# A change to a kernel

A Trainium2 kernel in Tile. Each change is traced through the code before it is run; then its result is given, and at the end why.

## The kernel

This version passes the check below.

~~~python
from contextlib import ExitStack
import concourse.bass as bass
import concourse.tile as tile
from concourse import mybir
from concourse._compat import with_exitstack
from concourse.masks import make_identity
F32 = mybir.dt.float32
AF = mybir.ActivationFunctionType
ALU = mybir.AluOpType
AX = mybir.AxisListType
PSUM = bass.MemoryType.PSUM
DRAM = bass.MemoryType.DRAM
P = 128
EPS = 1e-5
SLOPE = 0.01
BIG = 1e16
FMAX = 3.4028234663852886e38
@with_exitstack
def kernel_body(
    ctx: ExitStack,
    tc: tile.TileContext,
    x: bass.AP,
    adj: bass.AP,
    w0: bass.AP,
    b0: bass.AP,
    src_proj: bass.AP,
    trg_proj: bass.AP,
    wks: bass.AP,
    wqs: bass.AP,
    wvs: bass.AP,
    wo: bass.AP,
    out: bass.AP,
):
    nc = tc.nc
    N, DM = x.shape
    H, D = src_proj.shape[1:]
    HD = H * D
    NB = N // P
    KC = DM // P
    HC = HD // P
    HG = H // 2
    GW = HG * D
    RPT = P // H
    assert DM == 512 and HD == 512 and N % 2048 == 0
    const = ctx.enter_context(tc.tile_pool(name="const", bufs=1))
    dram = ctx.enter_context(tc.tile_pool(name="dram", bufs=1, space=DRAM))
    ident = const.tile([P, P], F32, name="ident")
    make_identity(nc, ident)
    eps = const.tile([P, 1], F32, name="eps")
    nc.gpsimd.memset(eps, EPS)
    d1_d = dram.tile([P, NB, HD], F32, name="d1_d")
    trg_d = dram.tile([NB * H, P], F32, name="trg_d")
    x1_d = dram.tile([N, DM], F32, name="x1_d")
    q_d = dram.tile([P, HC, N], F32, name="q_d")
    def normed(pool, xt):
        stats = pool.tile([P, 6], F32, name="stats")
        nc.vector.bn_stats(stats, xt)
        mv = pool.tile([P, 2], F32, name="mv")
        nc.vector.bn_aggr(mv, stats)
        rstd = pool.tile([P, 1], F32, name="rstd")
        nc.scalar.activation(rstd, mv[:, 1:2], AF.Sqrt, bias=eps)
        nc.vector.reciprocal(rstd, rstd)
        hn = pool.tile([P, DM], F32, name="hn")
        nc.vector.tensor_scalar(hn, xt, mv[:, 0:1], rstd, ALU.subtract, ALU.mult)
        return hn
    l0 = ExitStack()
    keep = l0.enter_context(tc.tile_pool(name="l0keep", bufs=1))
    src = keep.tile([P, NB, H], F32, name="src")
    with tc.tile_pool(name="p0c", bufs=1) as pc, tc.tile_pool(name="p0", bufs=3) as pw, tc.tile_pool(
        name="p0t", bufs=3, space=PSUM
    ) as pst, tc.tile_pool(name="p0m", bufs=3, space=PSUM) as psm:
        wn = pc.tile([P, HC, DM], F32, name="wn")
        nc.sync.dma_start(wn, w0.rearrange("(c p) i -> p c i", p=P))
        bb = pc.tile([P, HD], F32, name="bb")
        nc.sync.dma_start(bb, b0.partition_broadcast(P))
        proj = pc.tile([P, 2, HD], F32, name="proj")
        nc.sync.dma_start(proj[:, 0, :], src_proj.rearrange("x h d -> (x h d)").partition_broadcast(P))
        nc.sync.dma_start(proj[:, 1, :], trg_proj.rearrange("x h d -> (x h d)").partition_broadcast(P))
        trg = pc.tile([P, NB, H], F32, name="trg")
        wt = pc.tile([P, KC, HD], F32, name="wt")
        for kc in range(KC):
            tp = pst.tile([P, 512], F32, tag="tp", name="wtp")
            for c in range(HC):
                nc.tensor.transpose(tp[:, bass.ts(c, P)], wn[:, c, bass.ts(kc, P)], ident)
            nc.vector.tensor_copy(wt[:, kc, :], tp)
        for rb in range(NB):
            xt = pw.tile([P, DM], F32, name="xt")
            nc.sync.dma_start(xt, x[bass.ts(rb, P), :])
            hn = normed(pw, xt)
            tp = pst.tile([P, 512], F32, tag="tp", name="htp")
            for kc in range(KC):
                nc.tensor.transpose(tp[:, bass.ts(kc, P)], hn[:, bass.ts(kc, P)], ident)
            hT = pw.tile([P, DM], F32, name="hT")
            nc.scalar.activation(hT, tp, AF.Relu)
            mp = psm.tile([P, HD], F32, name="mp")
            for kc in range(KC):
                nc.tensor.matmul(
                    mp, lhsT=hT[:, bass.ts(kc, P)], rhs=wt[:, kc, :],
                    start=(kc == 0), stop=(kc == KC - 1),
                )
            d1 = pw.tile([P, HD], F32, name="d1")
            nc.vector.tensor_add(d1, mp, bb)
            nc.sync.dma_start(d1_d[:, rb, :], d1)
            pr = pw.tile([P, 2, HD], F32, name="pr")
            for s in range(2):
                nc.gpsimd.tensor_mul(pr[:, s, :], d1, proj[:, s, :])
            for s, dst in ((0, src), (1, trg)):
                nc.vector.tensor_reduce(
                    dst[:, rb, :], pr[:, s, :].rearrange("p (h d) -> p h d", d=D), AX.X, ALU.add
                )
        trg_rows = trg.rearrange("p rb h -> p (rb h)")
        for k in range(NB // RPT):
            tp = pst.tile([P, 512], F32, tag="tp", name="ttp")
            nc.tensor.transpose(tp[:, :P], trg_rows[:, bass.ts(k, P)], ident)
            tt = pw.tile([P, P], F32, name="tt")
            nc.vector.tensor_copy(tt, tp[:, :P])
            nc.sync.dma_start(trg_d[bass.ts(k, P), :], tt)
    HALF = N // 2
    with tc.tile_pool(name="a0k", bufs=1) as pk, tc.tile_pool(name="a0a", bufs=4) as pa, tc.tile_pool(
        name="a0t", bufs=5
    ) as pt, tc.tile_pool(name="a0p", bufs=3) as pp, tc.tile_pool(name="a0s", bufs=3) as psb, tc.tile_pool(
        name="a0tr", bufs=3, space=PSUM
    ) as ptr, tc.tile_pool(name="a0o", bufs=2, space=PSUM) as po:
        def scores0(trg_b, adj_rows, src_col):
            ts_, nm2, sm2 = [], psb.tile([P, 2], F32, name="nm2"), psb.tile([P, 2], F32, name="sm2")
            for f in range(2):
                t = pt.tile([P, HALF], F32, name="t")
                nc.scalar.activation(t, trg_b[:, bass.ts(f, HALF)], AF.Identity, bias=src_col)
                nc.vector.scalar_tensor_tensor(t, t, SLOPE, t, ALU.mult, ALU.max)
                nc.vector.tensor_tensor_reduce(
                    out=t, in0=t, in1=adj_rows[f], scale=-1.0, scalar=FMAX,
                    op0=ALU.add, op1=ALU.min, accum_out=nm2[:, f : f + 1],
                )
                ts_.append(t)
            nm = psb.tile([P, 1], F32, name="nm")
            nc.vector.tensor_reduce(nm, nm2, AX.X, ALU.min)
            for f in range(2):
                nc.scalar.activation(
                    ts_[f], ts_[f], AF.Exp, bias=nm, scale=-1.0, accum_out=sm2[:, f : f + 1]
                )
            return ts_, sm2
        def gather0(g, rb, hh, xt, v, ts_, sm2):
            o = po.tile([P, D], F32, name="o")
            nq = N // 1024
            for q in range(nq):
                tr = ptr.tile([P, 1024], F32, name="tr")
                per = nq // 2
                for j in range(8):
                    nc.tensor.transpose(
                        tr[:, bass.ts(j, P)],
                        ts_[q // per][:, bass.ds((q % per) * 1024 + j * P, P)], ident,
                    )
                pT = pp.tile([P, 1024], F32, name="pT")
                if q % 4 == 3:
                    nc.vector.tensor_copy(pT, tr)
                else:
                    nc.scalar.copy(pT, tr)
                for j in range(8):
                    mb = q * 8 + j
                    nc.tensor.matmul(
                        o, lhsT=pT[:, bass.ts(j, P)], rhs=v[:, mb, bass.ts(hh, D)],
                        start=(mb == 0), stop=(mb == NB - 1),
                    )
            den = psb.tile([P, 1], F32, name="den")
            nc.vector.tensor_reduce(den, sm2, AX.X, ALU.add)
            nc.vector.reciprocal(den, den)
            cols = xt[:, bass.ts(hh, D)]
            nc.vector.scalar_tensor_tensor(cols, o, den, cols, ALU.mult, ALU.add)
            if hh == HG - 1:
                nc.sync.dma_start(x1_d[bass.ts(rb, P), bass.ts(g, GW)], xt)
        pending = None
        for g in range(2):
            trg_b = []
            v = pk.tile([P, NB, GW], F32, name="v")
            for hh in range(HG):
                tb = pk.tile([P, N], F32, tag=f"tb{hh}", name=f"tb{hh}")
                nc.sync.dma_start(
                    tb.rearrange("p (rb n) -> p rb n", n=P),
                    trg_d.rearrange("(rb h) n -> h rb n", h=H)[g * HG + hh].partition_broadcast(P),
                )
                trg_b.append(tb)
            nc.sync.dma_start(v, d1_d[:, :, bass.ts(g, GW)])
            for rb in range(NB):
                halves = []
                for f in range(2):
                    a = pa.tile([P, HALF], F32, name="a")
                    nc.sync.dma_start(a, adj[bass.ts(rb, P), bass.ts(f, HALF)])
                    halves.append(a)
                xt = psb.tile([P, GW], F32, name="xt")
                nc.sync.dma_start(xt, x[bass.ts(rb, P), bass.ts(g, GW)])
                for hh in range(HG):
                    ts_, sm2 = scores0(trg_b[hh], halves, src[:, rb, g * HG + hh : g * HG + hh + 1])
                    if pending is not None:
                        gather0(*pending)
                    pending = (g, rb, hh, xt, v, ts_, sm2)
        gather0(*pending)
    l0.close()
    k_d = dram.tile([P, HC, N], F32, name="k_d")
    v_d = dram.tile([P, NB, HD], F32, name="v_d")
    att_d = dram.tile([N, HD], F32, name="att_d")
    with tc.tile_pool(name="p2c", bufs=1) as pc, tc.tile_pool(name="p2", bufs=2) as pw, tc.tile_pool(
        name="p2b", bufs=2
    ) as pb, tc.tile_pool(name="p2t", bufs=3, space=PSUM) as pst, tc.tile_pool(
        name="p2m", bufs=4, space=PSUM
    ) as psm:
        ws = []
        for nm_, w in (("wk", wks), ("wq", wqs), ("wv", wvs)):
            wt = pc.tile([P, KC, HD], F32, name=nm_)
            for h in range(H):
                nc.scalar.dma_start(
                    wt[:, :, bass.ts(h, D)], w[h].rearrange("(kc p) d -> p kc d", p=P)
                )
            ws.append(wt)
        wk, wq, wv = ws
        for nb in range(N // 512):
            hT = pb.tile([P, KC, 512], F32, name="hT")
            for j in range(4):
                rb = nb * 4 + j
                xt = pw.tile([P, DM], F32, name="xt")
                nc.sync.dma_start(xt, x1_d[bass.ts(rb, P), :])
                hn = normed(pw, xt)
                tp = pst.tile([P, KC, P], F32, name="tp")
                for kc in range(KC):
                    nc.tensor.transpose(tp[:, kc, :], hn[:, bass.ts(kc, P)], ident)
                nc.scalar.activation(hT[:, :, bass.ts(j, P)], tp, AF.Relu)
            qs = pb.tile([P, HC, 512], F32, name="qs")
            ks = pb.tile([P, HC, 512], F32, name="ks")
            for c in range(HC):
                for w, kind in ((wk, 0), (wq, 1)):
                    mp = psm.tile([P, 512], F32, tag="mp", name="mp")
                    for kc in range(KC):
                        nc.tensor.matmul(
                            mp, lhsT=w[:, kc, bass.ts(c, P)], rhs=hT[:, kc, :],
                            start=(kc == 0), stop=(kc == KC - 1),
                        )
                    if kind == 0:
                        nc.vector.tensor_copy(ks[:, c, :], mp)
                    else:
                        nc.scalar.mul(qs[:, c, :], mp, -1.0 / D**0.5)
            nc.sync.dma_start(q_d[:, :, bass.ts(nb, 512)], qs)
            nc.sync.dma_start(k_d[:, :, bass.ts(nb, 512)], ks)
            vs = pb.tile([P, 4, HD], F32, name="vs")
            for j in range(4):
                mp = psm.tile([P, 512], F32, tag="mp", name="mpv")
                for kc in range(KC):
                    nc.tensor.matmul(
                        mp, lhsT=hT[:, kc, bass.ts(j, P)], rhs=wv[:, kc, :],
                        start=(kc == 0), stop=(kc == KC - 1),
                    )
                nc.vector.tensor_copy(vs[:, j, :], mp)
            nc.sync.dma_start(v_d[:, bass.ts(nb, 4), :], vs)
    CH = 1024
    NCH = N // CH
    GR = 2
    NG = NB // GR
    STEPS = GR * NCH
    MB = NB // STEPS
    LEAD = STEPS + 1
    PR = 2 * D
    with tc.tile_pool(name="a1w", bufs=1) as pk, tc.tile_pool(name="a1kv", bufs=NCH) as pkv, tc.tile_pool(
        name="a1a", bufs=9
    ) as pa, tc.tile_pool(name="a1t", bufs=24) as pt, tc.tile_pool(name="a1p", bufs=7) as pp, tc.tile_pool(
        name="a1q", bufs=3
    ) as pq, tc.tile_pool(name="a1x", bufs=1) as px, tc.tile_pool(name="a1s", bufs=12) as psb, tc.tile_pool(
        name="a1sc", bufs=3, space=PSUM
    ) as psc, tc.tile_pool(name="a1tr", bufs=4, space=PSUM) as ptr, tc.tile_pool(
        name="a1o", bufs=1, space=PSUM
    ) as po:
        wot = pk.tile([P, HC, DM], F32, name="wot")
        nc.scalar.dma_start(wot, wo.rearrange("h d o -> (h d) o").rearrange("(c p) o -> p c o", p=P))
        class Group:
            def __init__(self, c, g):
                self.c, self.g = c, g
                self.t = {}
                self.nm = {}
                self.pT = {}
        kv = {c: ([], []) for c in range(HC)}
        def load_keys(c, q):
            k = pkv.tile([P, CH], F32, name="kc")
            nc.sync.dma_start(k, k_d[:, c, bass.ts(q, CH)])
            kv[c][0].append(k)
        def load_values(c, q):
            v = pkv.tile([P, CH // P, PR], F32, name="vc")
            nc.sync.dma_start(v, v_d[:, bass.ts(q, CH // P), bass.ts(c, PR)])
            kv[c][1].append(v)
        def load_queries(G):
            G.q = pq.tile([P, GR * P], F32, name="q")
            nc.sync.dma_start(G.q, q_d[:, G.c, bass.ts(G.g, GR * P)])
        def penalty(G, r, q):
            rb = G.g * GR + r
            a = pa.tile([P, CH], F32, name="a")
            nc.sync.dma_start(a, adj[bass.ts(rb, P), bass.ts(q, CH)])
            if rb * P // CH == q:
                diag = a[:, bass.ds(rb * P - q * CH, P)]
                nc.gpsimd.tensor_scalar(diag, diag, 0.0, None, ALU.max)
                nc.vector.tensor_max(diag, diag, ident)
            nc.gpsimd.tensor_scalar(a, a, 0.0, -1.0, ALU.max, ALU.add)
            nc.gpsimd.tensor_scalar(a, a, -BIG, None, ALU.mult)
            return a
        def scores(G, r, q, half):
            if half == 0:
                G.t[r, q] = [pt.tile([P, CH], F32, name="t") for _ in range(2)]
                if q == 0:
                    G.nm[r] = [psb.tile([P, 2 * NCH], F32, name="nm8") for _ in range(2)]
            ks = kv[G.c][0]
            sc = [psc.tile([P, 512], F32, name="sc") for _ in range(2)]
            for h in range(2):
                nc.tensor.matmul(
                    sc[h],
                    lhsT=G.q[h * D : (h + 1) * D, bass.ts(r, P)],
                    rhs=ks[q][h * D : (h + 1) * D, bass.ts(half, 512)],
                    start=True, stop=True,
                )
            return sc
        def masked(G, r, q, half, sc, a):
            for h in range(2):
                cols = bass.ts(half, 512)
                nc.vector.tensor_tensor_reduce(
                    out=G.t[r, q][h][:, cols], in0=sc[h], in1=a[:, cols], scale=1.0, scalar=FMAX,
                    op0=ALU.add, op1=ALU.min, accum_out=G.nm[r][h][:, 2 * q + half : 2 * q + half + 1],
                )
        def smallest(G, r):
            for h in range(2):
                nm = psb.tile([P, 1], F32, name="nm")
                nc.vector.tensor_reduce(nm, G.nm[r][h], AX.X, ALU.min)
                G.nm[r, h] = nm
            if r == 0:
                G.sm = psb.tile([P, GR * 2, NCH], F32, name="sm")
        def exps(G, r, q):
            for h in range(2):
                t = G.t[r, q][h]
                nc.scalar.activation(
                    t, t, AF.Exp, bias=G.nm[r, h], scale=-1.0, accum_out=G.sm[:, r * 2 + h, q : q + 1]
                )
        def turned(G, i):
            trs = []
            for b in range(MB):
                mb = i * MB + b
                q, at = mb * P // CH, mb * P % CH
                tr = ptr.tile([P, 512], F32, tag="tr", name="tr")
                for h in range(2):
                    for r in range(GR):
                        nc.tensor.transpose(
                            tr[:, bass.ts(h * GR + r, P)], G.t[r, q][h][:, bass.ds(at, P)], ident
                        )
                trs.append(tr)
            return trs
        def taken(G, i, trs, b):
            pT = pp.tile([P, 512], F32, name="pT")
            if b == MB - 1:
                nc.vector.tensor_copy(pT, trs[b])
            else:
                nc.scalar.copy(pT, trs[b])
            G.pT[i, b] = pT
        def weighted(G, i):
            vs = kv[G.c][1]
            if i == 0:
                G.o = po.tile([P, GR * P], F32, name="o")
            for b in range(MB):
                mb = i * MB + b
                q, at = mb * P // CH, mb % (CH // P)
                pT = G.pT.pop((i, b))
                for h in range(2):
                    nc.tensor.matmul(
                        G.o[h * D : (h + 1) * D, :],
                        lhsT=vs[q][:, at, bass.ts(h, D)],
                        rhs=pT[:, bass.ts(h, GR * P)],
                        start=(mb == 0), stop=(mb == NB - 1),
                    )
        def finish(G):
            oT = px.tile([P, GR * P], F32, name="oT")
            nc.scalar.copy(oT, G.o)
            den = psb.tile([P, GR * 2], F32, name="den")
            nc.vector.tensor_reduce(den, G.sm, AX.X, ALU.add)
            nc.vector.reciprocal(den, den)
            back = ptr.tile([P, 512], F32, tag="tr", name="back")
            for r in range(GR):
                nc.tensor.transpose(back[:, bass.ts(r, P)], oT[:, bass.ts(r, P)], ident)
            att = px.tile([P, GR * 2, D], F32, name="att")
            nc.vector.tensor_mul(
                att, back[:, : GR * P].rearrange("p (u d) -> p u d", d=D),
                den.unsqueeze(2).to_broadcast([P, GR * 2, D]),
            )
            nc.sync.dma_start(
                att_d[bass.ts(G.g, GR * P), bass.ts(G.c, PR)].rearrange("(r p) d -> p r d", p=P),
                att.rearrange("p (r h) d -> p r (h d)", h=2),
            )
        def project(rb):
            xt = px.tile([P, DM], F32, name="xt")
            nc.sync.dma_start(xt, x1_d[bass.ts(rb, P), :])
            at = px.tile([P, HD], F32, name="at")
            nc.sync.dma_start(at, att_d[bass.ts(rb, P), :])
            tr = ptr.tile([P, 512], F32, tag="tr", name="atr")
            for c in range(HC):
                nc.tensor.transpose(tr[:, bass.ts(c, P)], at[:, bass.ts(c, P)], ident)
            aT = px.tile([P, HD], F32, name="aT")
            nc.scalar.copy(aT, tr)
            o = ptr.tile([P, 512], F32, tag="tr", name="oo")
            for c in range(HC):
                nc.tensor.matmul(
                    o, lhsT=aT[:, bass.ts(c, P)], rhs=wot[:, c, :], start=(c == 0), stop=(c == HC - 1)
                )
            nc.vector.tensor_add(xt, xt, o)
            nc.sync.dma_start(out[bass.ts(rb, P), :], xt)
        groups = [Group(c, g) for c in range(HC) for g in range(NG)]
        with tc.manual_schedule():
            pens = {}
            def prefetch(n):
                if n < len(groups) * STEPS:
                    G, k = groups[n // STEPS], n % STEPS
                    if k == 0:
                        load_queries(G)
                    pens[n] = penalty(G, k // NCH, k % NCH)
            AHEAD = 5
            for q in range(NCH):
                load_keys(0, q)
                load_values(0, q)
            for n in range(AHEAD):
                prefetch(n)
            for s in range(len(groups) * STEPS + LEAD + 1):
                prefetch(s + AHEAD)
                c, at = divmod(s + NCH - 1, NG * STEPS)
                if 0 < c < HC and at < NCH:
                    load_keys(c, at)
                c, at = divmod(s - LEAD - 1 + STEPS - 3, NG * STEPS)
                if 0 < c < HC and at < STEPS and at % 2 == 0:
                    load_values(c, at // 2)
                make = s < len(groups) * STEPS
                if make:
                    G, k = groups[s // STEPS], s % STEPS
                    r, q = k // NCH, k % NCH
                n = s - LEAD
                turn = 0 <= n < len(groups) * STEPS
                if turn:
                    T, i = groups[n // STEPS], n % STEPS
                    trs = turned(T, i)
                if make:
                    sc = scores(G, r, q, 0)
                if turn:
                    for b in range(MB):
                        taken(T, i, trs, b)
                if make:
                    masked(G, r, q, 0, sc, pens[s])
                if n >= 1:
                    W, w = groups[(n - 1) // STEPS], (n - 1) % STEPS
                    weighted(W, w)
                if make:
                    sc = scores(G, r, q, 1)
                    masked(G, r, q, 1, sc, pens.pop(s))
                    if q == NCH - 1:
                        smallest(G, r)
                e = s - NCH
                if 0 <= e < len(groups) * STEPS:
                    exps(groups[e // STEPS], e % STEPS // NCH, e % STEPS % NCH)
                if n >= 1 and w == STEPS - 1:
                    finish(W)
                    if W.c == HC - 1 and W.g > 0:
                        for r in range(GR):
                            project((W.g - 1) * GR + r)
            for r in range(GR):
                project((NG - 1) * GR + r)
_INS = [
    "x", "adj", "L0_gnn_W", "L0_gnn_b", "L0_gnn_src_proj", "L0_gnn_trg_proj",
    "L1_gnn_Wks", "L1_gnn_Wqs", "L1_gnn_Wvs", "L1_gnn_Wo",
]
def kernel(**inputs):
    import numpy as _np
    import concourse.bacc as _bacc
    import concourse.tile as _tile
    from concourse import mybir as _mybir
    from concourse.bass_utils import run_bass_kernel_spmd as _run
    nc = _bacc.Bacc("TRN2", target_bir_lowering=False, num_devices=1)
    arrays, args = {}, []
    for name in _INS:
        a = _np.ascontiguousarray(inputs[name])
        arrays[f"in_{name}_dram"] = a
        args.append(nc.dram_tensor(f"in_{name}_dram", a.shape, _mybir.dt.from_np(a.dtype), kind="ExternalInput").ap())
    shape = tuple(inputs["x"].shape)
    args.append(nc.dram_tensor("out_0_dram", shape, F32, kind="ExternalOutput").ap())
    with _tile.TileContext(nc) as tc:
        kernel_body(tc, *args)
    r = _run(nc, [arrays], core_ids=[0])
    return r.results[0]["out_0_dram"]
~~~

## The check

Each version is built for the chip and then run in the instruction-level simulator with its race detector on. The run must end, and the outputs must be finite and agree with the reference within bounds. A version can fail by a data race, a semaphore race, a deadlock, NaN or inf, wrong values, a read of memory that it has not written, or a refusal by the build. The simulator fills memory that was never written with NaN and refuses most reads of bytes that still belong to an earlier tile. Tile gives a tile its slot at its first write; tiles of one tag take their slots in the order in which the code first writes them, while other ready work may be reordered; a deadlock over slots is found when the kernel is built. The race detector takes semaphore waits and drains, with what follows from them, as order. Queue order serves between TensorE's matmuls and transposes, except in the row-tile case below; on another engine it does not order a compute instruction's write after an earlier compute instruction's read, whatever the distance. It also counts as data races, when nothing orders them, two engines on one PSUM bank and 32-partition quadrant, reads included; two matmuls from different row tiles of one tiling mode into one bank and quadrant; and two Pool instructions in which different Q7 cores both read or both write the same 16 partitions, the cores being counted from each operand's start partition. A wait on an engine's compute instruction covers its earlier compute instructions. Most reads of SBUF or PSUM bytes last written under another tensor's name are refused, padding included.

## Change 1, to the kernel above

~~~diff
--- before.py
+++ after.py
@@ -49,7 +49,7 @@
     eps = const.tile([P, 1], F32, name="eps")
     nc.gpsimd.memset(eps, EPS)
     d1_d = dram.tile([P, NB, HD], F32, name="d1_d")
-    trg_d = dram.tile([NB * H, P], F32, name="trg_d")
+    trg_d = dram.tile([H, N], F32, name="trg_d")
     x1_d = dram.tile([N, DM], F32, name="x1_d")
     q_d = dram.tile([P, HC, N], F32, name="q_d")
     def normed(pool, xt):
@@ -114,90 +114,182 @@
             nc.tensor.transpose(tp[:, :P], trg_rows[:, bass.ts(k, P)], ident)
             tt = pw.tile([P, P], F32, name="tt")
             nc.vector.tensor_copy(tt, tp[:, :P])
-            nc.sync.dma_start(trg_d[bass.ts(k, P), :], tt)
-    HALF = N // 2
-    with tc.tile_pool(name="a0k", bufs=1) as pk, tc.tile_pool(name="a0a", bufs=4) as pa, tc.tile_pool(
-        name="a0t", bufs=5
-    ) as pt, tc.tile_pool(name="a0p", bufs=3) as pp, tc.tile_pool(name="a0s", bufs=3) as psb, tc.tile_pool(
+            for j in range(RPT):
+                nc.sync.dma_start(trg_d[:, bass.ts(k * RPT + j, P)], tt[j * H : (j + 1) * H, :])
+    CH = 2048
+    NCH = N // CH
+    GR = 2
+    NG = NB // GR
+    PR = 2 * D
+    PAIRS = H // 2
+    STEPS = GR * 2 * NCH
+    MB = NB // STEPS
+    TW = 1024
+    LEAD = STEPS + 1
+    with tc.tile_pool(name="a0k", bufs=1) as pk, tc.tile_pool(name="a0v", bufs=4) as pv, tc.tile_pool(
+        name="a0a", bufs=3
+    ) as pa, tc.tile_pool(name="a0t", bufs=14) as pt, tc.tile_pool(name="a0p", bufs=4) as pp, tc.tile_pool(
+        name="a0x", bufs=1
+    ) as px, tc.tile_pool(name="a0s", bufs=4) as psb, tc.tile_pool(
         name="a0tr", bufs=3, space=PSUM
     ) as ptr, tc.tile_pool(name="a0o", bufs=2, space=PSUM) as po:
-        def scores0(trg_b, adj_rows, src_col):
-            ts_, nm2, sm2 = [], psb.tile([P, 2], F32, name="nm2"), psb.tile([P, 2], F32, name="sm2")
-            for f in range(2):
-                t = pt.tile([P, HALF], F32, name="t")
-                nc.scalar.activation(t, trg_b[:, bass.ts(f, HALF)], AF.Identity, bias=src_col)
-                nc.vector.scalar_tensor_tensor(t, t, SLOPE, t, ALU.mult, ALU.max)
-                nc.vector.tensor_tensor_reduce(
-                    out=t, in0=t, in1=adj_rows[f], scale=-1.0, scalar=FMAX,
-                    op0=ALU.add, op1=ALU.min, accum_out=nm2[:, f : f + 1],
-                )
-                ts_.append(t)
-            nm = psb.tile([P, 1], F32, name="nm")
-            nc.vector.tensor_reduce(nm, nm2, AX.X, ALU.min)
-            for f in range(2):
-                nc.scalar.activation(
-                    ts_[f], ts_[f], AF.Exp, bias=nm, scale=-1.0, accum_out=sm2[:, f : f + 1]
-                )
-            return ts_, sm2
-        def gather0(g, rb, hh, xt, v, ts_, sm2):
-            o = po.tile([P, D], F32, name="o")
-            nq = N // 1024
-            for q in range(nq):
-                tr = ptr.tile([P, 1024], F32, name="tr")
-                per = nq // 2
-                for j in range(8):
-                    nc.tensor.transpose(
-                        tr[:, bass.ts(j, P)],
-                        ts_[q // per][:, bass.ds((q % per) * 1024 + j * P, P)], ident,
-                    )
-                pT = pp.tile([P, 1024], F32, name="pT")
-                if q % 4 == 3:
+        class Group:
+            def __init__(self, c, g):
+                self.c, self.g = c, g
+                self.t = {}
+                self.nm = {}
+                self.pT = {}
+        feats = {c: [] for c in range(PAIRS)}
+        targets = {}
+        rows_of_adj = {}
+        def load_targets(c):
+            targets[c] = []
+            for h in range(2):
+                tb = pk.tile([P, N], F32, tag=f"tb{h}", name=f"tb{h}")
+                nc.sync.dma_start(tb, trg_d[2 * c + h].partition_broadcast(P))
+                targets[c].append(tb)
+        def load_feats(c, q):
+            per = NB // 4
+            v = pv.tile([P, per, PR], F32, name="v")
+            nc.sync.dma_start(v, d1_d[:, bass.ts(q, per), bass.ts(c, PR)])
+            feats[c].append(v)
+        def load_adj(G, r, f):
+            a = pa.tile([P, CH], F32, name="a")
+            nc.sync.dma_start(a, adj[bass.ts(G.g * GR + r, P), bass.ts(f, CH)])
+            rows_of_adj[G, r, f] = a
+        def leaky(G, r, h, f):
+            t = pt.tile([P, CH], F32, name="t")
+            rb = G.g * GR + r
+            nc.scalar.activation(
+                t, targets[G.c][h][:, bass.ts(f, CH)], AF.Identity,
+                bias=src[:, rb, 2 * G.c + h : 2 * G.c + h + 1],
+            )
+            nc.vector.scalar_tensor_tensor(t, t, SLOPE, t, ALU.mult, ALU.max)
+            G.t[r, h, f] = t
+        def masked(G, r, h, f):
+            t = G.t[r, h, f]
+            if f == 0:
+                G.nm[r, h] = psb.tile([P, NCH + 1], F32, name="nm2")
+            nm = G.nm[r, h]
+            nc.vector.tensor_tensor_reduce(
+                out=t, in0=t, in1=rows_of_adj[G, r, f], scale=-1.0, scalar=FMAX,
+                op0=ALU.add, op1=ALU.min, accum_out=nm[:, f : f + 1],
+            )
+            if f == NCH - 1:
+                nc.vector.tensor_reduce(nm[:, NCH : NCH + 1], nm[:, :NCH], AX.X, ALU.min)
+            if (r, h, f) == (0, 0, 0):
+                G.sm = psb.tile([P, GR * 2, NCH], F32, name="sm")
+        def exps(G, r, h, f):
+            t = G.t[r, h, f]
+            u = r * 2 + h
+            nc.scalar.activation(
+                t, t, AF.Exp, bias=G.nm[r, h][:, NCH : NCH + 1], scale=-1.0,
+                accum_out=G.sm[:, u, f : f + 1],
+            )
+        def turned(G, i):
+            trs = []
+            for b in range(MB):
+                mb = i * MB + b
+                f, at = mb * P // CH, mb * P % CH
+                if b % 2 == 0:
+                    tr = ptr.tile([P, TW], F32, name="tr")
+                    trs.append(tr)
+                for h in range(2):
+                    for r in range(GR):
+                        nc.tensor.transpose(
+                            tr[:, bass.ts(b % 2 * 4 + h * GR + r, P)], G.t[r, h, f][:, bass.ds(at, P)], ident
+                        )
+            return trs
+        def taken(G, i, trs):
+            for j, tr in enumerate(trs):
+                pT = pp.tile([P, TW], F32, name="pT")
+                if j == 1 and i % 3 == 1:
+                    nc.scalar.copy(pT, tr)
+                else:
                     nc.vector.tensor_copy(pT, tr)
-                else:
-                    nc.scalar.copy(pT, tr)
-                for j in range(8):
-                    mb = q * 8 + j
+                G.pT[i, j] = pT
+        def weighted(G, i):
+            if i == 0:
+                G.o = po.tile([P, GR * P], F32, name="o")
+            for b in range(MB):
+                mb = i * MB + b
+                pT = G.pT[i, b // 2]
+                for h in range(2):
                     nc.tensor.matmul(
-                        o, lhsT=pT[:, bass.ts(j, P)], rhs=v[:, mb, bass.ts(hh, D)],
+                        G.o[h * D : (h + 1) * D, :],
+                        lhsT=feats[G.c][mb // (NB // 4)][:, mb % (NB // 4), bass.ts(h, D)],
+                        rhs=pT[:, bass.ts(b % 2 * 2 + h, GR * P)],
                         start=(mb == 0), stop=(mb == NB - 1),
                     )
-            den = psb.tile([P, 1], F32, name="den")
-            nc.vector.tensor_reduce(den, sm2, AX.X, ALU.add)
+        def finish(G):
+            rows, cols = bass.ts(G.g, GR * P), bass.ts(G.c, PR)
+            xt = px.tile([P, GR, PR], F32, name="xt")
+            nc.sync.dma_start(xt, x[rows, cols].rearrange("(r p) d -> p r d", p=P))
+            oT = px.tile([P, GR * P], F32, name="oT")
+            nc.vector.tensor_copy(oT, G.o)
+            den = psb.tile([P, GR * 2], F32, name="den")
+            nc.vector.tensor_reduce(den, G.sm, AX.X, ALU.add)
             nc.vector.reciprocal(den, den)
-            cols = xt[:, bass.ts(hh, D)]
-            nc.vector.scalar_tensor_tensor(cols, o, den, cols, ALU.mult, ALU.add)
-            if hh == HG - 1:
-                nc.sync.dma_start(x1_d[bass.ts(rb, P), bass.ts(g, GW)], xt)
-        pending = None
-        for g in range(2):
-            trg_b = []
-            v = pk.tile([P, NB, GW], F32, name="v")
-            for hh in range(HG):
-                tb = pk.tile([P, N], F32, tag=f"tb{hh}", name=f"tb{hh}")
-                nc.sync.dma_start(
-                    tb.rearrange("p (rb n) -> p rb n", n=P),
-                    trg_d.rearrange("(rb h) n -> h rb n", h=H)[g * HG + hh].partition_broadcast(P),
-                )
-                trg_b.append(tb)
-            nc.sync.dma_start(v, d1_d[:, :, bass.ts(g, GW)])
-            for rb in range(NB):
-                halves = []
-                for f in range(2):
-                    a = pa.tile([P, HALF], F32, name="a")
-                    nc.sync.dma_start(a, adj[bass.ts(rb, P), bass.ts(f, HALF)])
-                    halves.append(a)
-                xt = psb.tile([P, GW], F32, name="xt")
-                nc.sync.dma_start(xt, x[bass.ts(rb, P), bass.ts(g, GW)])
-                for hh in range(HG):
-                    ts_, sm2 = scores0(trg_b[hh], halves, src[:, rb, g * HG + hh : g * HG + hh + 1])
-                    if pending is not None:
-                        gather0(*pending)
-                    pending = (g, rb, hh, xt, v, ts_, sm2)
-        gather0(*pending)
+            back = ptr.tile([P, TW], F32, tag="tr", name="back")
+            for r in range(GR):
+                nc.tensor.transpose(back[:, bass.ts(r, P)], oT[:, bass.ts(r, P)], ident)
+            att = px.tile([P, GR * 2, D], F32, name="att")
+            nc.vector.tensor_mul(
+                att, back[:, : GR * P].rearrange("p (u d) -> p u d", d=D),
+                den.unsqueeze(2).to_broadcast([P, GR * 2, D]),
+            )
+            nc.gpsimd.tensor_add(xt, xt, att.rearrange("p (r h) d -> p r (h d)", h=2))
+            nc.sync.dma_start(x1_d[rows, cols].rearrange("(r p) d -> p r d", p=P), xt)
+        groups = [Group(c, g) for c in range(PAIRS) for g in range(NG)]
+        total = len(groups) * STEPS
+        def step(n):
+            k = n % STEPS
+            return groups[n // STEPS], k // (2 * NCH), k // NCH % 2, k % NCH
+        with tc.manual_schedule():
+            load_targets(0)
+            for q in range(4):
+                load_feats(0, q)
+            AHEAD = 3
+            for n in range(AHEAD):
+                G, r, h, f = step(n)
+                if h == 0:
+                    load_adj(G, r, f)
+            leaky(*step(0))
+            for s in range(total + LEAD + 1):
+                n = s + AHEAD
+                if n < total:
+                    G, r, h, f = step(n)
+                    if h == 0:
+                        load_adj(G, r, f)
+                c, at = divmod(s + 1, NG * STEPS)
+                if 0 < c < PAIRS and at == 0:
+                    load_targets(c)
+                c, at = divmod(s - LEAD - 1 + STEPS - 3, NG * STEPS)
+                if 0 < c < PAIRS and at < STEPS and at % 2 == 0:
+                    load_feats(c, at // 2)
+                n = s - LEAD
+                turn = 0 <= n < total
+                if turn:
+                    T, i = groups[n // STEPS], n % STEPS
+                    trs = turned(T, i)
+                if 0 <= s - 2 < total:
+                    exps(*step(s - 2))
+                if s < total:
+                    masked(*step(s))
+                if s + 1 < total:
+                    leaky(*step(s + 1))
+                if turn:
+                    taken(T, i, trs)
+                if n >= 1:
+                    W, w = groups[(n - 1) // STEPS], (n - 1) % STEPS
+                    weighted(W, w)
+                    if w == STEPS - 1:
+                        finish(W)
     l0.close()
     k_d = dram.tile([P, HC, N], F32, name="k_d")
     v_d = dram.tile([P, NB, HD], F32, name="v_d")
     att_d = dram.tile([N, HD], F32, name="att_d")
+    pen_d = dram.tile([N, N], F32, name="pen_d")
     with tc.tile_pool(name="p2c", bufs=1) as pc, tc.tile_pool(name="p2", bufs=2) as pw, tc.tile_pool(
         name="p2b", bufs=2
     ) as pb, tc.tile_pool(name="p2t", bufs=3, space=PSUM) as pst, tc.tile_pool(
@@ -261,7 +353,7 @@
         name="a1a", bufs=9
     ) as pa, tc.tile_pool(name="a1t", bufs=24) as pt, tc.tile_pool(name="a1p", bufs=7) as pp, tc.tile_pool(
         name="a1q", bufs=3
-    ) as pq, tc.tile_pool(name="a1x", bufs=1) as px, tc.tile_pool(name="a1s", bufs=12) as psb, tc.tile_pool(
+    ) as pq, tc.tile_pool(name="a1x", bufs=1) as px, tc.tile_pool(name="a1j", bufs=2) as pj, tc.tile_pool(name="a1s", bufs=12) as psb, tc.tile_pool(
         name="a1sc", bufs=3, space=PSUM
     ) as psc, tc.tile_pool(name="a1tr", bufs=4, space=PSUM) as ptr, tc.tile_pool(
         name="a1o", bufs=1, space=PSUM
@@ -288,15 +380,21 @@
             nc.sync.dma_start(G.q, q_d[:, G.c, bass.ts(G.g, GR * P)])
         def penalty(G, r, q):
             rb = G.g * GR + r
+            rows, cols = bass.ts(rb, P), bass.ts(q, CH)
             a = pa.tile([P, CH], F32, name="a")
-            nc.sync.dma_start(a, adj[bass.ts(rb, P), bass.ts(q, CH)])
+            if G.c > 0:
+                nc.sync.dma_start(a, pen_d[rows, cols])
+                return a
+            nc.sync.dma_start(a, adj[rows, cols])
             if rb * P // CH == q:
                 diag = a[:, bass.ds(rb * P - q * CH, P)]
-                nc.gpsimd.tensor_scalar(diag, diag, 0.0, None, ALU.max)
                 nc.vector.tensor_max(diag, diag, ident)
-            nc.gpsimd.tensor_scalar(a, a, 0.0, -1.0, ALU.max, ALU.add)
-            nc.gpsimd.tensor_scalar(a, a, -BIG, None, ALU.mult)
+            nc.gpsimd.tensor_scalar(a, a, 0.0, None, ALU.max)
+            nc.gpsimd.tensor_scalar(a, a, -1.0, -BIG, ALU.add, ALU.mult)
             return a
+        def keep_penalty(G, r, q, a):
+            if G.c == 0:
+                nc.sync.dma_start(pen_d[bass.ts(G.g * GR + r, P), bass.ts(q, CH)], a)
         def scores(G, r, q, half):
             if half == 0:
                 G.t[r, q] = [pt.tile([P, CH], F32, name="t") for _ in range(2)]
@@ -385,16 +483,19 @@
                 att_d[bass.ts(G.g, GR * P), bass.ts(G.c, PR)].rearrange("(r p) d -> p r d", p=P),
                 att.rearrange("p (r h) d -> p r (h d)", h=2),
             )
-        def project(rb):
-            xt = px.tile([P, DM], F32, name="xt")
+        def fetched(rb):
+            xt = pj.tile([P, DM], F32, name="xt")
             nc.sync.dma_start(xt, x1_d[bass.ts(rb, P), :])
-            at = px.tile([P, HD], F32, name="at")
+            at = pj.tile([P, HD], F32, name="at")
             nc.sync.dma_start(at, att_d[bass.ts(rb, P), :])
+            return xt, at
+        def projection(rb, xt, at):
             tr = ptr.tile([P, 512], F32, tag="tr", name="atr")
             for c in range(HC):
                 nc.tensor.transpose(tr[:, bass.ts(c, P)], at[:, bass.ts(c, P)], ident)
             aT = px.tile([P, HD], F32, name="aT")
             nc.scalar.copy(aT, tr)
+            yield
             o = ptr.tile([P, 512], F32, tag="tr", name="oo")
             for c in range(HC):
                 nc.tensor.matmul(
@@ -402,9 +503,19 @@
                 )
             nc.vector.tensor_add(xt, xt, o)
             nc.sync.dma_start(out[bass.ts(rb, P), :], xt)
+        def projections(G):
+            yield
+            rows = [fetched(G.g * GR + r) for r in range(GR)]
+            yield
+            yield
+            for r in range(GR):
+                for _ in projection(G.g * GR + r, *rows[r]):
+                    yield
+                yield
         groups = [Group(c, g) for c in range(HC) for g in range(NG)]
         with tc.manual_schedule():
             pens = {}
+            after = iter(())
             def prefetch(n):
                 if n < len(groups) * STEPS:
                     G, k = groups[n // STEPS], n % STEPS
@@ -419,6 +530,8 @@
                 prefetch(n)
             for s in range(len(groups) * STEPS + LEAD + 1):
                 prefetch(s + AHEAD)
+                if s < len(groups) * STEPS:
+                    keep_penalty(groups[s // STEPS], s % STEPS // NCH, s % NCH, pens[s])
                 c, at = divmod(s + NCH - 1, NG * STEPS)
                 if 0 < c < HC and at < NCH:
                     load_keys(c, at)
@@ -439,6 +552,7 @@
                 if turn:
                     for b in range(MB):
                         taken(T, i, trs, b)
+                next(after, None)
                 if make:
                     masked(G, r, q, 0, sc, pens[s])
                 if n >= 1:
@@ -454,11 +568,10 @@
                     exps(groups[e // STEPS], e % STEPS // NCH, e % STEPS % NCH)
                 if n >= 1 and w == STEPS - 1:
                     finish(W)
-                    if W.c == HC - 1 and W.g > 0:
-                        for r in range(GR):
-                            project((W.g - 1) * GR + r)
-            for r in range(GR):
-                project((NG - 1) * GR + r)
+                    if W.c == HC - 1:
+                        after = projections(W)
+            for _ in after:
+                pass
 _INS = [
     "x", "adj", "L0_gnn_W", "L0_gnn_b", "L0_gnn_src_proj", "L0_gnn_trg_proj",
     "L1_gnn_Wks", "L1_gnn_Wqs", "L1_gnn_Wvs", "L1_gnn_Wo",
~~~

### Trace

1. The hunks in order.
- `trg_d` becomes `[H, N]`.
- The transposed `tt` goes out in `RPT` slices of 8 partitions.
- Layer 0 is rewritten over head pairs. SBUF tags: tb0/tb1, v(4), a(3), t(14), pT(4), xt/oT/att(1), nm2/sm/den(4). PSUM: tr(3 x 2 banks), o(2).
- `pen_d` `[N, N]` is new in DRAM.
- Layer 1 gains pool `a1j`(2). `penalty` is reordered and loads `pen_d` for `G.c > 0`; `keep_penalty` stores it.
- `project` becomes generators, advanced by `next(after, None)` before the first `masked`.

2. Sizes. PR = 2*D = 128 gives D=64 and H=8; the tag `nm8` of width `2 * NCH` gives N=4096 and NB=32. Layer 0 then has CH=2048, NCH=2, STEPS=8, MB=4, LEAD=9, NG=16, total=512. Layer 1 has CH=1024, NCH=4, STEPS=8.

3. `trg_d`. Column rb*8+h of `trg_rows` is row j*8+h of transpose k, with rb=16k+j. `trg_d[:, bass.ts(k * RPT + j, P)]` receives `tt[j * H : (j + 1) * H, :]`: head h, columns rb*128 on. For k=1, j=15 this is columns 3968..4095. Both k and all j cover 8 x 4096, and `trg_d[2 * c + h]` is a full row. Closed.

4. Space, layer 0, bytes per partition: tb 32768, v 16384, a 24576, t 114688, pT 16384, px 3072, small tiles 12 x 32 = 384, src 1024, ident 512, eps 32. The sum is 209824 against about 208 KiB. PSUM is 3*2 + 2*1 = 8 banks, with `back` sharing tag `tr`. Layer 1: wot 8192, kc+vc 32768, a 36864, t 98304, pT 14336, q 3072, oT+att+aT 4096, pj 8192, small 1920, const 544. The sum is 208288, with `src` closed by then. Both fit.

5. Do the 14 `t` slots suffice? Tile m is written at s=m-1. `turned` i=3 at s=12 ends group 0's f=0 tiles (0,2,4,6); i=7 at s=16 ends the f=1 tiles. Live after `leaky`: 13 at s=11; 17-4=13 at s=15; 21-8=13 at s=19. A strict rotation would give tile 15 (s=14) the slot of tile 1, held until s=16. Layer 1's 24 bufs contradict rotation: its tiles of step 15 would want those of step 3, read until s=16. Free-slot allocation resolves both, with a peak of 13.

6. The `a` tiles: 3 bufs. Loads are n=0,1 in the prologue, n=4 at s=1 and n=5 at s=2. At the top of s=2 the tiles of n=0,1,4 are held, and n=0 ends only with `masked(*step(2))` further down. Does the DMA for n=5 close a cycle? It waits on the sync queue for a Vector instruction. That instruction needs tile n=0 and t(2), which `leaky` made at s=1, and nothing behind the waiting DMA. The same holds at s=6 (n=9). A case after a finish: at s=17 the x1 store waits for att and Pool, all issued at s=17; at s=18 load n=21 waits for `masked(18)`, whose inputs were loaded before. No cycle. A slot whose release is written later can be accepted: layer 1 `pT` has 7 bufs while `taken` b=3 would be the eighth live tile before `weighted`.

7. Layer 0 dependencies. `exps` of step 0 at s=2 needs nm column 2, reduced in `masked` of step 1 at s=1. `turned` i=0 at s=9 needs f=0 up to k=6, whose exps was at s=8. k=7 (exps at s=9, after `turned`) is first read at i=4, s=13. nm2 lives from masked k to exps k+3, at most 3 of 4. sm lives about 16 steps with one group per 8, so at most 3 of 4. tr takes two per step, freed by `taken`, and `back` is a third after them. pT has two old and two new, exactly 4.

8. Change of pair, c=1. `load_targets(1)` is at s=127; the last old reader is `leaky(step(127))` at s=126, the first new one at s=127 after the load. `load_feats(1, 0)` is at s=133; old quarter 0 ends with w=1 at s=131. Quarter 3 is loaded at s=139; its old reader was at s=137 and its first new reader is w=6 at s=144. The first new `weighted` is at s=138, after quarter 0. Closed.

9. Layout. `turned` puts (b, h, r) at column block b%2*4+2h+r; `weighted` reads 256 columns from (b%2*2+h)*256, the same place. The output halves are partitions 0-63 and 64-127. These are different column tiles in different quadrants, so start at mb=0 clears only its own half; the Trainium skill's PSUM page gives the zero region as bank x written quadrants. `back` column r*128+h*64+d matches unit u=2r+h of `sm` and `den`. `xt` is `[P, GR, PR]`, and att viewed as "p r (h d)" agrees. The Pool add reads SBUF only and starts at partition 0, so each core keeps its own partitions. Values equal x + o/den as before.

10. `penalty`. `max(diag, ident)` then `max(.,0)` equals the old order, since ident is never negative. Adding -1 and multiplying by -BIG is the old arithmetic. `pen_d` for group (1,0) step 0 is read at s=123; its writer is `keep_penalty` at s=0. In general the read at n-5 follows the write at n-128 (or n-256, n-384). `s % NCH` equals `s % STEPS % NCH` as 8 is a multiple of 4, so every block is written under this name. The store waits for Pool work issued five steps before; a holds at most 6 plus a store in flight, of 9. Tile orders the slot's reuse after the store.

11. Projection ticks. After finish at s: s+1 nothing, s+2 fetch, s+3 nothing, s+4 atr and aT for row 0, s+5 oo and output, s+6 and s+7 row 1, s+8 the generator ends before the next `finish`. After the last finish the tail loop drains it. The att_d rows of all four c are stored by then.

12. Can atr or oo deadlock over `tr` (4 banks)? All four are held by `turned`. The first frees when `taken` b=0 runs on ScalarE, which has a free pT slot (4 old + 3 = 7). `taken` b=3 waits on `weighted`, which stands behind atr or oo on TensorE; atr or oo needs only b=0's slot. Then `weighted` runs, b=3 follows, and `nc.vector.tensor_add(xt, xt, o)` follows b=3. aT is single: row 1's copy waits for row 0's oo, issued earlier on TensorE. `pj` has two of each, `xt` freed by the output DMAs and `at` by the transposes before the next fetch. No cycle.

13. Weighing. No fault was met. The riskiest accesses are the fourth `a` tile at s=2, closed by `masked(*step(2))` having no dependence on that load, and the `tr` slot taken by atr ahead of `weighted`, closed by `nc.scalar.copy(pT, trs[b])` at b=0. What is left is how the builder treats slots under `manual_schedule` and the 3 KiB of spare SBUF. The forecast is a pass.

Verdict before the run: it passes the check (chance of passing: 82 in 100).

### Result

The version passed the check.

## Why change 1 passed

A near version deadlocked:

~~~text
DeadlockException: Deadlock detected!
Tile atr_45369 (needed by I-45370, InstMatmult from kernel.py::494) is waiting for a slot of tag 'tr' of pool 'a1tr' (bufs=4); all of that tag's slots are held by tr_45349, tr_45354, tr_45359, tr_45364.
If the tiles on a line above must be live at the same time, raise bufs= for their tag or give some of them another tag.
  line 592, in kernel: with _tile.TileContext(nc) as tc:
~~~

From that version to this one:

~~~diff
--- before.py
+++ after.py
@@ -162,7 +162,8 @@
             rb = G.g * GR + r
             nc.scalar.activation(
-                t, targets[G.c][h][:, bass.ts(f, CH)], AF.Prelu,
-                bias=src[:, rb, 2 * G.c + h : 2 * G.c + h + 1], alpha=SLOPE,
+                t, targets[G.c][h][:, bass.ts(f, CH)], AF.Identity,
+                bias=src[:, rb, 2 * G.c + h : 2 * G.c + h + 1],
             )
+            nc.vector.scalar_tensor_tensor(t, t, SLOPE, t, ALU.mult, ALU.max)
             G.t[r, h, f] = t
         def masked(G, r, h, f):
@@ -547,5 +548,4 @@
                     T, i = groups[n // STEPS], n % STEPS
                     trs = turned(T, i)
-                next(after, None)
                 if make:
                     sc = scores(G, r, q, 0)
@@ -553,4 +553,5 @@
                     for b in range(MB):
                         taken(T, i, trs, b)
+                next(after, None)
                 if make:
                     masked(G, r, q, 0, sc, pens[s])
~~~

`turned` writes MB = 4 tiles of tag `tr` in `a1tr`, which has 4 bufs, so after it every slot is taken. The projection's `atr` needs a fifth live tile and can get a slot only when a `taken` copy has read one. In this version `next(after, None)` stands after the loop over `taken`, so `nc.scalar.copy(pT, trs[b])` for b=0 precedes `nc.scalar.copy(aT, tr)` on ScalarE. Its pT slot is free too: four old tiles plus three new fit the 7 bufs. `atr` then waits only for work already ahead of it.

The near version advanced the generator between `turned` and `scores`. Its message names exactly this: `atr_45369` waits while four `tr_` tiles hold all slots. The likely cycle is that `aT`'s copy stands ahead of the copies for b=0 to 2 on ScalarE and waits for `atr`. The VectorE copy for b=3 cannot break it: pT tiles are first written in code order, and the copies for b=0 to 2 are stuck.

The deciding rule comes from the code's order, which `manual_schedule` keeps on each engine, together with the check's text: slots are given at first write, and tiles of one tag are written in code order. The message confirms it. The build stopped there, so no program reached a chip.

The trace in hindsight. The forecast was right. Step 12 decided it: it counts four `tr` slots filled by `turned` and closes on the b=0 copy, the very order that the near version lacked. The recounts agree: 209824 and 208288 bytes against about 208 KiB, a peak of 13 live `t` tiles in 14 slots, feature loads at s=133 and s=139, and generator ticks ending at s+8. Step 2 took N=4096 from the name `nm8`, a guess at an unprinted shape. Step 6 leaned on the builder accepting a slot release written later. The pass settles that doubt for this build, and the one on slots under `manual_schedule` in step 13.

To carry over. When work that borrows a PSUM tag is interleaved into a manually scheduled loop, count the tag's live tiles at the exact insertion point. Check that a copy which frees one stands ahead of the borrower's own copy on the same engine.
